# A change to a kernel

A Trainium2 kernel in raw Bass. Each change is traced through the code before it is run; then its result is given, and at the end why.

## The inputs

From the reference program:

~~~python
kernel_name = 'mk_flamingo_gated_d2_seqx_r4_5b1e0a'
~~~

The reference program's inputs, by name, type and shape:

~~~text
x: float32 [32, 256, 256]
ctx_1024: float32 [32, 120, 256]
g_xattn: float32 [2]
g_ffn: float32 [2]
L0_xattn_Wq: float32 [256, 256]
L0_xattn_Wkv: float32 [256, 512]
L0_xattn_Wo: float32 [256, 256]
L0_xattn_bo: float32 [256]
L0_ffn_w_router: float32 [8, 256]
L0_ffn_w1: float32 [8, 256, 352]
L0_ffn_w2: float32 [8, 352, 256]
L0_ffn_w3: float32 [8, 256, 352]
L1_xattn_qln_g: float32 [256]
L1_xattn_qln_b: float32 [256]
L1_xattn_kvln_g: float32 [256]
L1_xattn_kvln_b: float32 [256]
L1_xattn_Wq: float32 [256, 256]
L1_xattn_Wk: float32 [256, 256]
L1_xattn_Wv: float32 [256, 256]
L1_xattn_Wg: float32 [256, 256]
L1_xattn_bg: float32 [256]
L1_xattn_Wo: float32 [256, 256]
L1_ffn_w1: float32 [1024, 256]
L1_ffn_conv_w: float32 [1024, 1, 3]
L1_ffn_conv_b: float32 [1024]
L1_ffn_w2: float32 [256, 1024]
~~~

## The kernel

This version passes the check below. Parts that the changes do not touch are left out, as marked.

~~~python
from contextlib import ExitStack
import numpy as np
import concourse.bass as bass
from concourse import mybir
ALU = mybir.AluOpType
ACT = mybir.ActivationFunctionType
F32 = mybir.dt.float32
BF16 = mybir.dt.bfloat16
AX_X = mybir.AxisListType.X
P = 128
B, N, D = 32, 256, 256
S = 120
H = 16
HD = D // H
NT = N // P
KC = D // P
NP = H // 2
SCALE = float(HD) ** -0.5
# ... lines 19 to 21 left out
        self.n, self.half, self.par = n, half, par
    def back(self, k):
        if isinstance(self.n, int) and self.n < k:
            return None
        return Batch(self.n - k, self.half - (k + 1 - self.par) // 2, (self.par - k) % 2)
class Signal:
    def __init__(self, sem, steps):
        self.sem, self.steps = sem, steps.split()
        assert len(set(self.steps)) == len(self.steps)
    def wait(self, eng, batch, step):
        if batch is not None:
            eng.wait_ge(self.sem, batch.n * len(self.steps) + self.steps.index(step) + 1)
# ... lines 34 to 51 left out
def attention(nc, sem, a, layer, src, dst, extra=None):
    first = layer == 0
    tag = f"a{layer}_"
    with ExitStack() as ctx:
        def sb(name, shape, dt):
            return ctx.enter_context(nc.sbuf_tensor(tag + name, shape, dt))
# ... lines 58 to 63 stand in the diff
            cos = sb("cos", [P, NT, D], F32)
            sin = sb("sin", [P, NT, D], F32)
            rc = sb("rc", [P, NT, D], F32)
            rs = sb("rs", [P, NT, D], F32)
            qf = sb("qf", [P, NT, D], F32)
            k_cos = sb("k_cos", [P, D], F32)
            k_sin = sb("k_sin", [P, D], F32)
            kf = sb("kf", [P, D], F32)
        else:
# ... lines 73 to 76 left out
            cg = sb("cg", [P, KC, S], F32)
            gate = sb("gate", [P, 2, NT, D], F32)
            og = sb("og", [P, NT, D], F32)
        pairmask = sb("pairmask", [P, 2], F32)
        onehot = sb("onehot", [P, H * S], F32)
        NS = NT if first else NT + 1
# ... lines 83 to 101 left out
        ca = sb("ca", [P, 2, KC, S], F32) if first else sb("ca", [P, 2, D], F32)
# ... lines 103 to 105 left out
        rstd = sb("rstd", [P, NS], F32)
        xn = sb("xn", [P, NT, D], F32)
        xt_hi, xt_lo = sb("xt_hi", [P, KC, N], BF16), sb("xt_lo", [P, KC, N], BF16)
        ct_hi, ct_lo = sb("ct_hi", [P, KC, S], BF16), sb("ct_lo", [P, KC, S], BF16)
        qx = sb("qx", [P, NT, NP, 96], BF16)
# ... lines 111 to 124 stand in the diff
        x1 = sb("x1", [P, 2, NT, D], F32)
        ps_t = psum("ps_t", [P, 512])
        ps_q = psum("ps_q", [P, 512])
        ps_kv = psum("ps_kv", [P, 512])
        ps_x = psum("ps_x", [P, 512])
        ps_s = psum("ps_s", [P, 2, 2, 512])
# ... lines 131 to 133 left out
        s_low = sem(tag + "low")
        x_ld = [sem(f"{tag}x_ld{i}") for i in range(2)]
        c_ld = [sem(f"{tag}c_ld{i}") for i in range(2)]
        r_ld = [sem(f"{tag}r_ld{i}") for i in range(2)]
        o_st = [sem(f"{tag}o_st{i}") for i in range(2)]
        s_half = sem(tag + "half")
        nv = Signal(sem(tag + "nv"), "stats0 stats1 mean0 mean1 norm0 norm1" if first else
# ... lines 141 to 155 stand in the diff
        tb = Signal(sem(tag + "tb"), "biased")
        x_t = src.rearrange("b (t p) d -> b p t d", p=P)
        out_t = dst.rearrange("b (t p) d -> b p t d", p=P)
        if first:
            res_t = x_t
# ... lines 161 to 172 left out
        consts = [(ident[:, :], a["ident"]), (pairmask[:, :], a["pairmask"]), (onehot[96:128, :], a["onehot"]),
                  (tg[:, :], a["gates"]), (bias[:, :], a["bo"] if first else a["bg"])]
        consts += [(cos[:, :, :], a["cos"]), (sin[:, :, :], a["sin"])] if first else [(affine[:, :], a["affine"])]
        N_CONST = 16 * len(consts)
        N_CONST_POOL = 5 if first else 9
# ... lines 178 to 187 left out
        def _(sp):
# ... lines 189 to 192 left out
            def begin(soon):
                p = soon.par
                nv.wait(sp, soon.back(2), "norm1")
                if soon.back(2) is not None:
                    sp.wait_ge(m_st[p], 16 * soon.half)
                    merged(sp, soon.back(2))
                sp.dma_start(xa[:, p, :, :], x_t[soon.n]).then_inc(x_ld[p], 16)
                sp.dma_start(where[:, p, :], places[soon.n]).then_inc(w_ld[p], 16)
            def step(soon, pre, front, back, tail):
                if soon is not None and not first:
                    begin(soon)
                if pre is not None:
                    p = pre.par
                    if first:
                        nv.wait(sp, pre.back(2), "norm1")
                        sp.dma_start(xa[:, p, :, :], x_t[pre.n]).then_inc(x_ld[p], 16)
                        ng.wait(sp, pre.back(2), "c_lo")
                        sp.dma_start(ca[:, p, :, :], a["ctxT"][pre.n]).then_inc(c_ld[p], 16)
                    else:
                        nv.wait(sp, pre.back(2), "norm2")
                        sp.dma_start(ca[0:S, p, :], a["ctx"][pre.n]).then_inc(c_ld[p], 16)
                        merged(sp, pre)
                        sp.dma_start(res_t[pre.n], xa[:, p, :, :]).then_inc(m_st[p], 16)
                if back is not None:
# ... lines 217 to 220 left out
                if tail is not None:
                    store(tail.back(1))
            def store(done):
                if done is not None:
# ... lines 225 to 233 left out
        def _(gp):
            nc.gpsimd.memset(half[:, :], -0.5).then_inc(s_low, 1)
            nc.gpsimd.memset(oneeps[:, :], 1.0).then_inc(s_low, 1)
            nc.gpsimd.memset(eps[:, :], EPS).then_inc(s_low, 1)
            gp.wait_ge(s_low, 3)
            if not first:
                nc.gpsimd.memset(oneeps[:, 0:NT], 1.0 + EPS).then_inc(s_low, 1)
# ... lines 241 to 248 stand in the diff
            gp.wait_ge(s_const, N_CONST)
            for _name, at, hi, lo in weights:
                nc.gpsimd.tensor_tensor(lo[:, :, :].rearrange("p k n -> p (k n)"), stage[:, at:at + KC * hi.shape[2]],
# ... lines 252 to 262 stand in the diff
                    nc.gpsimd.tensor_tensor(ve[:, :], mv[:, :, 1], eps[:, :], ALU.add).then_inc(ng.sem, 1)
                else:
                    nc.gpsimd.tensor_tensor(ve[:, :], mv[:, :, 1], oneeps[:, :], ALU.mult).then_inc(ng.sem, 1)
                    ng.wait(gp, pre, "var0")
                    nc.gpsimd.tensor_tensor(ve[:, :], ve[:, :], eps[:, :], ALU.add).then_inc(ng.sem, 1)
                ng.wait(gp, pre, "var")
                nv.wait(gp, pre.back(1), "norm1" if first else "norm2")
                nc.gpsimd.tensor_tensor(rstd[:, :], ve[:, :], half[:, :], ALU.pow).then_inc(ng.sem, 1)
            def context_low(pre):
                na.wait(gp, pre, "c_hi")
                fe.wait(gp, pre.back(1), "kv")
                nc.gpsimd.tensor_tensor(ct_lo[:, :, :], ca[:, pre.par, :, :], ct_hi[:, :, :],
                                        ALU.subtract).then_inc(ng.sem, 1)
            def add_bias(tail):
                gp.wait_ge(r_ld[tail.par], 16 * (tail.half + 1))
                tv.wait(gp, tail.back(1), "sum")
                nc.gpsimd.tensor_tensor(xb[:, :, :], xr[:, tail.par, :, :], bias[:, :].unsqueeze(1).to_broadcast([P, NT, D]),
                                        ALU.add).then_inc(tb.sem, 1)
            def gather(b, k):
                if b.back(2) is not None:
# ... lines 283 to 288 left out
                nc.gpsimd.tensor_tensor(pace[:, :], half[:, 0:1], half[:, 0:1], ALU.mult).then_inc(gd.sem, 1)
                for t in range(NT):
                    at = 2 * t + k
                    nc.gpsimd.indirect_dma_start(xa[:, b.par, t, :], None, y_rows[:, :],
                                                 bass.IndirectOffsetOnAxis(ap=where[:, b.par, at:at + 1], axis=0),
                                                 compute_op=ALU.add).then_inc(y_ld[k][t][b.par], 16)
# ... lines 295 to 315 stand in the diff
            act.wait_ge(s_const, N_CONST)
            act.wait_ge(s_w, 48)
            nc.scalar.activation(identb[:, :], ident[:, :], ACT.Copy).then_inc(s_set, 1)
            for par in range(2):
                nc.scalar.activation(k2[96:128, par, :, :].rearrange("p h s -> p (h s)"), onehot[96:128, :], ACT.Copy).then_inc(s_set, 1)
            nc.scalar.activation(tg[:, :], tg[:, :], ACT.Tanh).then_inc(s_set, 1)
            if first:
                act.wait_ge(s_set, 4)
                nc.scalar.activation(bias[:, :], bias[:, :], ACT.Copy, scale=tg[:, 0:1]).then_inc(s_set, 1)
            else:
                nc.scalar.activation(bias_hi[:, :], bias[:, :], ACT.Copy).then_inc(s_set, 1)
            for _name, at, hi, _lo in weights:
                ins = nc.scalar.activation(hi[:, :, :].rearrange("p k n -> p (k n)"), stage[:, at:at + KC * hi.shape[2]], ACT.Copy)
            ins.then_inc(s_set, 1)
            act.wait_ge(s_low, N_CONST_POOL)
            def step(soon, pre, front, back, tail):
                n, f, b, t = pre is not None, front is not None, back is not None, tail is not None
# ... lines 333 to 343 stand in the diff
                    for c in range(KC):
                        nc.scalar.activation(ct_hi[:, c, :], ps_kv[:, c * S:(c + 1) * S], ACT.Identity,
                                             bias=affine[:, 3 * KC + c:3 * KC + c + 1],
                                             scale=affine[:, 2 * KC + c:2 * KC + c + 1]).then_inc(fa.sem, 1)
                if t:
                    te.wait(act, tail, "oT")
                    te.wait(act, tail.back(1), "proj")
                    nc.scalar.activation(ot_hi[:, :, :].rearrange("p k n -> p (k n)"), ps_t[:, :], ACT.Copy).then_inc(ta.sem, 1)
                if f:
# ... lines 353 to 355 left out
                    if first:
                        nc.scalar.activation(xt_hi[:, :, :].rearrange("p k n -> p (k n)"), ps_q[:, :], ACT.Copy).then_inc(fa.sem, 1)
                    else:
                        for c in range(KC):
                            nc.scalar.activation(xt_hi[:, c, :], ps_q[:, c * N:(c + 1) * N], ACT.Identity,
# ... lines 361 to 367 stand in the diff
                    fe.wait(act, front.back(1), "kT")
                    nc.scalar.activation(kx[0:S, :, 0:32], (kf[0:S, :] if first else ps_kv[0:S, 0:D]).rearrange("p (c d) -> p c d", d=32),
                                         ACT.Copy).then_inc(fa.sem, 1)
                def maxima():
                    be.wait(act, back, "mT")
                    bv.wait(act, back.back(1), "m_all")
                    nc.scalar.activation(mt[:, :], ps_t[0:2 * H, 0:N // 2].bitcast(BF16), ACT.Copy).then_inc(ba.sem, 1)
# ... lines 375 to 380 left out
                if n and first:
                    act.wait_ge(c_ld[pre.par], 16 * (pre.half + 1))
                    ng.wait(act, pre.back(1), "c_lo")
                    fe.wait(act, pre.back(1), "kv")
                    nc.scalar.activation(ct_hi[:, :, :], ca[:, pre.par, :, :], ACT.Copy).then_inc(na.sem, 1)
                def queries():
                    if first:
                        fv.wait(act, front, "q_rot")
# ... lines 389 to 393 left out
                    nc.scalar.activation(qx[:, :, :, 0:32], q_src, ACT.Copy).then_inc(fa.sem, 1)
# ... lines 395 to 402 left out
                if f and not first:
                        fe.wait(act, front, "g")
                        bv.wait(act, front.back(2), "gated")
                        nc.scalar.activation(gate[:, p, :, :].rearrange("p t d -> p (t d)"), ps_x[:, :], ACT.Tanh, scale=0.5).then_inc(fa.sem, 1)
# ... lines 407 to 409 left out
                if f:
                    fe.wait(act, front, "kT")
                    be.wait(act, front.back(2), "sc3")
                    nc.scalar.activation(k2[0:96, p, :, :].rearrange("p (c j) s -> p c j s", j=2)[:, :, 0, :],
                                         ps_t[0:96, 0:NP * S // 2].bitcast(BF16).rearrange("p (c s) -> p c s", s=S),
                                         ACT.Copy, scale=pairmask[0:96, 0:1]).then_inc(fa.sem, 1)
                    fe.wait(act, front, "qTa")
                    nc.scalar.activation(q2[0:96, p, 0:4, :].rearrange("p c n -> p (c n)"), ps_x[0:96, :].bitcast(BF16), ACT.Copy).then_inc(fa.sem, 1)
            staged(nc.scalar, step)
        @block.vector
        def _(dve):
            dve.wait_ge(s_const, N_CONST)
            dve.wait_ge(s_set, 4)
            dve.wait_ge(s_low, N_CONST_POOL)
            if not first:
                nc.vector.tensor_scalar(half_tg[:, :], tg[:, 2:3], 0.5, None, ALU.mult).then_inc(s_half, 1)
                dve.wait_ge(s_half, 1)
            def rope(dst_c, dst_s, src, table_c, table_s, meanwhile=lambda: None):
                nc.vector.tensor_tensor(dst_c, src, table_c, ALU.mult).then_inc(fv.sem, 1)
                sv = src.rearrange("p (h j d) -> p h j d", j=2, d=HD // 2)
                dv = dst_s.rearrange("p (h j d) -> p h j d", j=2, d=HD // 2)
                tv_ = table_s.rearrange("p (h j d) -> p h j d", j=2, d=HD // 2)
                meanwhile()
                for j in range(2):
                    nc.vector.tensor_tensor(dv[:, :, j, :], sv[:, :, 1 - j, :], tv_[:, :, j, :], ALU.mult).then_inc(fv.sem, 1)
            def statistics(pre):
                p = pre.par
                if first:
                    dve.wait_ge(x_ld[p], 16 * (pre.half + 1))
                else:
                    merged(dve, pre)
                for t in range(NT):
                    nc.vector.bn_stats(stats[:, t, :], xa[:, p, t, :]).then_inc(nv.sem, 1)
                if not first:
                    dve.wait_ge(c_ld[p], 16 * (pre.half + 1))
                    nc.vector.bn_stats(stats[0:S, NT, :], ca[0:S, p, :]).then_inc(nv.sem, 1)
                ng.wait(dve, pre.back(1), "rstd")
                nv.wait(dve, pre, "stats1" if first else "stats2")
                nc.vector.memset(tick[:, :], 0.0)
                for t in range(NT):
                    nc.vector.bn_aggr(mv[:, t, :], stats[:, t, :]).then_inc(nv.sem, 1)
                if not first:
                    nc.vector.bn_aggr(mv[0:S, NT, :], stats[0:S, NT, :]).then_inc(nv.sem, 1)
            def normalise(pre):
                p = pre.par
                ng.wait(dve, pre, "rstd")
                fe.wait(dve, pre.back(1), "xT")
                for t in range(NT):
                    nc.vector.tensor_scalar(xn[:, t, :], xa[:, p, t, :], mv[:, t, 0:1], rstd[:, t:t + 1],
                                            ALU.subtract, ALU.mult).then_inc(nv.sem, 1)
                if not first:
                    nc.vector.tensor_scalar(cn[0:S, :], ca[0:S, p, :], mv[0:S, NT, 0:1], rstd[0:S, NT:NT + 1],
                                            ALU.subtract, ALU.mult).then_inc(nv.sem, 1)
            def scaled(front, full, lo, hi, ps, n, at, last):
                for c in range(KC):
                    nc.vector.tensor_scalar(full[:, c, :], ps[:, c * n:(c + 1) * n], affine[:, at + c:at + c + 1],
                                            affine[:, at + KC + c:at + KC + c + 1], ALU.mult, ALU.add).then_inc(fv.sem, 1)
                fv.wait(dve, front, last)
                nc.vector.tensor_tensor(lo[:, :, :], full[:, :, :], hi[:, :, :], ALU.subtract).then_inc(fv.sem, 1)
            def step(soon, pre, front, back, tail):
                n, f, b, t = pre is not None, front is not None, back is not None, tail is not None
                def top(g):
                    be.wait(dve, back, f"ms{g}")
# ... lines 473 to 483 stand in the diff
                        tb.wait(dve, tail, "biased")
                    else:
                        dve.wait_ge(r_ld[tail.par], 16 * (tail.half + 1))
                    if tail.back(2) is not None:
                        dve.wait_ge(o_st[tail.par], 16 * tail.half)
# ... lines 489 to 494 stand in the diff
                    top(1)
                if f and not first:
                    fa.wait(dve, front, "c_hi")
                    fe.wait(dve, front.back(1), "kv")
                    scaled(front, cg, ct_lo, ct_hi, ps_kv, S, 2 * KC, "cg1")
                if t:
                    ta.wait(dve, tail, "o_hi")
                    te.wait(dve, tail.back(1), "proj")
                    nc.vector.tensor_tensor(ot_lo[:, :, :].rearrange("p k n -> p (k n)"), ps_t[:, :],
                                            ot_hi[:, :, :].rearrange("p k n -> p (k n)"), ALU.subtract).then_inc(tv.sem, 1)
                if f:
                    p = front.par
                    fa.wait(dve, front, "x_hi")
                    fe.wait(dve, front.back(1), "q" if first else "g")
                    if first:
                        nc.vector.tensor_tensor(xt_lo[:, :, :].rearrange("p k n -> p (k n)"), ps_q[:, :],
                                                xt_hi[:, :, :].rearrange("p k n -> p (k n)"), ALU.subtract).then_inc(fv.sem, 1)
                    else:
                        scaled(front, xg, xt_lo, xt_hi, ps_q, N, 0, "xg1")
                def spread_maxima():
                    if b:
                        ba.wait(dve, back, "mT")
                        be.wait(dve, back.back(2), "sc3")
# ... lines 518 to 535 stand in the diff
                    bv.wait(dve, back, "top3")
                    be.wait(dve, back.back(1), "mT")
                    nc.vector.tensor_copy(mx[:, :, 0:H], mneg[:, :, :]).then_inc(bv.sem, 1)
                    bv.wait(dve, back, "m_hi")
                    nc.vector.tensor_tensor(mx[:, :, H:2 * H], mneg[:, :, :], mx[:, :, 0:H], ALU.subtract).then_inc(bv.sem, 1)
                if f:
# ... lines 542 to 548 left out
                if f:
                    if first:
                        fv.wait(dve, front, "q_sin1")
                        fa.wait(dve, front.back(1), "q_hi")
                        nc.vector.tensor_tensor(qf[:, :, :], rc[:, :, :], rs[:, :, :], ALU.add).then_inc(fv.sem, 1)
                if t:
                    finish()
                if f:
                    fa.wait(dve, front, "k_hi")
                    fe.wait(dve, front.back(1), "kT")
                    nc.vector.tensor_copy(kx[0:S, :, 64:96], kx[0:S, :, 0:32]).then_inc(fv.sem, 1)
                    nc.vector.tensor_tensor(kx[0:S, :, 32:64], (kf[0:S, :] if first else ps_kv[0:S, 0:D]).rearrange("p (c d) -> p c d", d=32),
                                            kx[0:S, :, 0:32], ALU.subtract).then_inc(fv.sem, 1)
                    fa.wait(dve, front, "q_hi")
                    q_src = qf[:, :, :].rearrange("p t (c d) -> p t c d", d=32) if first else ps_q[:, :].rearrange("p (t c d) -> p t c d", t=NT, d=32)
# ... lines 564 to 596 stand in the diff
        @block.tensor
        def _(pe):
            pe.wait_ge(s_set, 6)
            pe.wait_ge(s_low, N_LOW)
            def product(dst, terms):
                for n, (l, r) in enumerate(terms):
                    last = nc.tensor.matmul(dst, l, r, start=(n == 0), stop=(n == len(terms) - 1))
                return last
# ... lines 605 to 607 left out
            def transposed(ps, rows_):
                for c in range(KC):
                    for t in range(NT):
                        last = nc.tensor.transpose(ps[:, c * N + t * P:c * N + (t + 1) * P], rows_[:, t, c * P:(c + 1) * P], ident[:, :])
                return last
            def step(soon, pre, front, back, tail):
                f, b = front is not None, back is not None
                def max_scores(g):
                    t = g // 2
# ... lines 617 to 624 stand in the diff
                        c = 4 * (g % 2) + j
                        last = nc.tensor.matmul(ps_s[:, g % 2, j // 2, (j % 2) * 2 * S:(j % 2 + 1) * 2 * S],
                                                q2[0:96, back.par, c, t * P:(t + 1) * P],
                                                k2[0:96, back.par, 2 * c:2 * c + 2, :].rearrange("p j s -> p (j s)"),
                                                start=True, stop=True)
                    last.then_inc(be.sem, 1)
                def scores(g):
                    if g == 0:
                        bv.wait(pe, back, "m_all")
                    if g >= 2:
                        ba.wait(pe, back, f"exp{g - 2}")
                    for j in range(4):
                        h = 4 * g + j
                        last = nc.tensor.matmul(ps_s[0:S, g % 2, j // 2, (j % 2) * N:(j % 2 + 1) * N],
                                                k2[:, back.par, h, :], q2[:, back.par, h // 2, :], start=True, stop=True)
                    last.then_inc(be.sem, 1)
# ... lines 641 to 646 left out
                def project_context():
                    if first:
                        na.wait(pe, front, "c_hi")
                        ng.wait(pe, front, "c_lo")
                    else:
                        fa.wait(pe, front, "c_hi")
# ... lines 653 to 658 stand in the diff
                if f and not first:
                    nv.wait(pe, front, "norm2")
                    fv.wait(pe, front.back(1), "q2b")
                    for c in range(KC):
                        last = nc.tensor.transpose(ps_kv[:, c * S:(c + 1) * S], cn[0:S, c * P:(c + 1) * P], ident[0:S, 0:S])
                    last.then_inc(fe.sem, 1)
                if tail is not None:
                    bv.wait(pe, tail, "o" if first else "gated")
                    if f:
                        fa.wait(pe, front.back(1), "k2a")
                        fv.wait(pe, front.back(1), "k2b")
                    transposed(ps_t, of if first else og).then_inc(te.sem, 1)
                if f:
                    nv.wait(pe, front, "norm1")
                    fv.wait(pe, front.back(1), "q_sin1" if first else "q_lo")
# ... lines 674 to 677 left out
                if f:
                    project_context()
                    fa.wait(pe, front, "x_hi")
                    fv.wait(pe, front, "x_lo")
                    for t in range(NT):
                        last = product(ps_q[:, t * D:(t + 1) * D],
                                       split_terms(xt_hi, xt_lo, slice(t * P, (t + 1) * P), wq_hi, wq_lo))
                    last.then_inc(fe.sem, 1)
                if b:
                    bv.wait(pe, back, "m_lo")
                    if tail is not None:
                        ta.wait(pe, tail, "o_hi")
                        tv.wait(pe, tail, "o_lo")
                    for t in range(NT):
                        last = nc.tensor.transpose(ps_t[0:2 * H, t * P // 2:(t + 1) * P // 2].bitcast(BF16), mx[:, t, :], identb[:, :])
                    last.then_inc(be.sem, 1)
                if tail is not None:
                    ta.wait(pe, tail, "o_hi")
                    tv.wait(pe, tail, "o_lo")
                    if f:
                        fa.wait(pe, front.back(1), "q2a")
                    for t in range(NT):
                        last = product(ps_x[:, t * D:(t + 1) * D],
                                       split_terms(ot_hi, ot_lo, slice(t * P, (t + 1) * P), wo_hi, wo_lo))
                    last.then_inc(te.sem, 1)
# ... lines 703 to 705 left out
                if f:
                    if not first:
                        if tail is not None:
                            tv.wait(pe, tail, "sum")
                        fa.wait(pe, front.back(1), "q2a")
                        for t in range(NT):
                            last = product(ps_x[:, t * D:(t + 1) * D],
                                           split_terms(xt_hi, xt_lo, slice(t * P, (t + 1) * P), wq_hi, wq_lo, D)
                                           + bias_terms)
                        last.then_inc(fe.sem, 1)
                    fv.wait(pe, front, "k_lo")
                    if b:
                        ba.wait(pe, back, "mT")
                    for c in range(NP):
                        last = nc.tensor.transpose(ps_t[0:96, c * S // 2:(c + 1) * S // 2].bitcast(BF16), kx[0:S, c, :], identb[0:S, 0:S])
# ... lines 721 to 724 left out
                if f:
                    fv.wait(pe, front, "q_lo")
                    queries_transposed(ps_kv, NP // 2)
                    if not first:
                        fa.wait(pe, front, "gate")
                    elif tail is not None:
# ... lines 731 to 750 stand in the diff
ROWS = 256
ROOM = B * N + ROWS
SPARE = 7 * ROWS
TILES = 2 * B * N // ROWS + E_ALL - 1
WIDE = 272
def experts(nc, sem, a, src, sent, back_rows, places):
# ... lines 757 to 764 left out
    with ExitStack() as ctx:
        def sb(name, shape, dt):
            return ctx.enter_context(nc.sbuf_tensor("e_" + name, shape, dt))
# ... lines 768 to 770 left out
        ident = sb("ident", [P, P], F32)
# ... lines 772 to 802 left out
        rstd = sb("rstd", [P, T], F32)
# ... lines 804 to 826 left out
        after = sb("after", [1, TILES, E], F32)
# ... lines 828 to 840 left out
        h_hi = h[:, :, :, :].bitcast(BF16).rearrange("p s c (n two) -> p s c n two", two=2)[:, :, :, :, 1]
# ... lines 842 to 851 left out
        s_low = sem("e_low")
# ... lines 853 to 859 left out
        rg = Signal(sem("e_rg"), "var rstd")
        rc = Signal(sem("e_rc"), "col1")
        re_ = Signal(sem("e_re"), "xT0 xT1 logit0 xT2 logit1 xT3 logit2 logit3 rank")
        ra = Signal(sem("e_ra"), "xf0 xf1 xf2 xf3 exp")
# ... lines 864 to 879 left out
        consts = [(ident[:, :], a["ident"]), (tg[:, :], a["gates"]), (numbers[:, :], a["numbers"]), (bases[:, :], a["bases"]), (ends[:, :], a["ends"]),
# ... lines 881 to 887 left out
        def _(sp):
# ... lines 889 to 894 left out
            def load_piece(i):
                if i >= 2:
                    sp.wait_ge(s_low, i - 1)
# ... lines 898 to 942 left out
        def _(gp):
# ... lines 944 to 949 left out
            def norms(g):
                nv.wait(gp, g, "mean")
                nc.gpsimd.tensor_tensor(ve[:, :], mv[:, :, 1], eps[:, :], ALU.add).then_inc(rg.sem, 1)
                rg.wait(gp, g, "var")
                nv.wait(gp, g.back(1), "norm")
                nc.gpsimd.tensor_tensor(rstd[:, :], ve[:, :], half[:, :], ALU.pow).then_inc(rg.sem, 1)
# ... lines 956 to 967 left out
            norms(groups[0])
            for g in groups:
                if g.n + 1 < GR:
                    norms(groups[g.n + 1])
# ... lines 972 to 982 left out
            for b in tiles:
                for c, _at, k in CH:
                    mh.wait(gp, b, f"h{c}")
                    md.wait(gp, b.back(2), "down")
                    nc.gpsimd.tensor_tensor(h_lo[0:k, b.par, c, :], h[0:k, b.par, c, :], h_hi[0:k, b.par, c, :],
                                            ALU.subtract).then_inc(mg.sem, 1)
        @block.scalar
        def _(act):
            act.wait_ge(s_const, N_CONST)
            nc.scalar.activation(tg[:, :], tg[:, :], ACT.Tanh).then_inc(s_act, 1)
            nc.scalar.activation(below[:, :], below_f[:, :], ACT.Copy).then_inc(s_act, 1)
            def high(i):
                act.wait_ge(s_w[i % 2], 16 * (i // 2 + 1))
                nc.scalar.activation(pieces[i][1], w_f[i % 2][:, 0:pieces[i][3]], ACT.Copy).then_inc(s_hi, 1)
            for g in groups:
                for q in range(PAIRS):
# ... lines 999 to 1003 left out
                    nc.scalar.activation(xf[:, q % 2, :, :].rearrange("p k n -> p (k n)"), ps_t[:, q % 2, :], ACT.Copy).then_inc(ra.sem, 1)
# ... lines 1005 to 1009 left out
            def rows_high(b):
                ue.wait(act, b, "xT")
                me.wait(act, b.back(2), "up2")
                nc.scalar.activation(xt_hi[:, b.par, :, :].rearrange("p k n -> p (k n)"), ps_t[:, b.par, :], ACT.Copy).then_inc(ua.sem, 1)
# ... lines 1014 to 1035 left out
        def _(dve):
# ... lines 1037 to 1041 left out
            def statistics(g):
                dve.wait_ge(x_ld[g.par], 16 * (g.n // 2 + 1))
                for t in range(T):
                    last = nc.vector.bn_stats(stats[:, t, :], xa[:, g.par, t, :])
                last.then_inc(nv.sem, 1)
                rg.wait(dve, g.back(1), "rstd")
                nv.wait(dve, g, "stats")
                nc.vector.memset(tick[:, :], 0.0)
                for t in range(T):
                    last = nc.vector.bn_aggr(mv[:, t, :], stats[:, t, :])
                last.then_inc(nv.sem, 1)
            def normalise(g):
                rg.wait(dve, g, "rstd")
# ... lines 1055 to 1061 left out
            def rank(g):
# ... lines 1063 to 1076 left out
                ra.wait(dve, g.back(1), "exp")
                nc.vector.tensor_tensor(drop[:, :, :], top[:, :, :], top[:, :, 0:1].to_broadcast([P, T, E]), ALU.subtract).then_inc(rv.sem, 1)
                rv.wait(dve, g, "whichf")
                for k in range(2):
                    nc.vector.tensor_tensor(is_k[:, k, :, :], numbers[:, :].unsqueeze(1).to_broadcast([P, T, E]),
                                            whichf[:, :, k:k + 1].to_broadcast([P, T, E]), ALU.is_equal).then_inc(rv.sem, 1)
                rv.wait(dve, g, "is1")
                re_.wait(dve, g.back(1), "rank")
                nc.vector.tensor_tensor(both[:, :, :], is_k[:, 0, :, :], is_k[:, 1, :, :], ALU.add).then_inc(rv.sem, 1)
            def gate(g):
                ra.wait(dve, g, "exp")
                nc.vector.tensor_reduce(total[:, :], ex[:, :, :], AX_X, ALU.add).then_inc(rv.sem, 1)
                rv.wait(dve, g, "total")
                nc.vector.reciprocal(rec[:, :], total[:, :]).then_inc(rv.sem, 1)
                rv.wait(dve, g, "rec")
                rc.wait(dve, g.back(2), "col1")
                nc.vector.scalar_tensor_tensor(pair[:, g.par, :, :], ex[:, :, 0:2], tg[:, 1:2], rec[:, :].unsqueeze(2).to_broadcast([P, T, 2]),
                                               ALU.mult, ALU.mult).then_inc(rv.sem, 1)
                rv.wait(dve, g, "pair")
                nc.vector.tensor_copy(xn[:, g.n % 3, :, D:D + 1], pair[:, g.par, :, 0:1]).then_inc(rv.sem, 1)
            def slots(g):
                re_.wait(dve, g, "rank")
                nc.vector.tensor_tensor(place[:, :, :], ps_y[:, 1, 0:T * E].rearrange("p (t e) -> p t e", e=E),
                                        bases[:, :].unsqueeze(1).to_broadcast([P, T, E]), ALU.add).then_inc(rv.sem, 1)
                rv.wait(dve, g, "place")
                for k in range(2):
                    nc.vector.tensor_tensor(found[:, :, k, :], is_k[:, k, :, :], place[:, :, :], ALU.mult).then_inc(rv.sem, 1)
                rv.wait(dve, g, "found1")
                nc.vector.tensor_reduce(slotf[:, g.n, :, :], found[:, :, :, :], AX_X, ALU.add).then_inc(rv.sem, 1)
# ... lines 1106 to 1110 left out
                nc.vector.tensor_reduce(more[:, :], both[:, :, :].rearrange("p t e -> p e t"), AX_X, ALU.add).then_inc(rv.sem, 1)
                rv.wait(dve, g, "more")
                nc.vector.tensor_tensor(seen[:, :], seen[:, :], more[:, :], ALU.add).then_inc(rv.sem, 1)
            def low(i):
                dve.wait_ge(s_hi, i + 1)
                nc.vector.tensor_tensor(pieces[i][2], w_f[i % 2][:, 0:pieces[i][3]], pieces[i][1], ALU.subtract).then_inc(s_low, 1)
# ... lines 1117 to 1178 left out
        def _(pe):
# ... lines 1180 to 1182 left out
            def product(to, terms):
                for i, (left, right) in enumerate(terms):
                    last = nc.tensor.matmul(to, left, right, start=(i == 0), stop=(i == len(terms) - 1))
                return last
# ... lines 1187 to 1241 left out
            def down(b, e):
                mg.wait(pe, b, f"lo{C - 1}")
                my.wait(pe, b.back(2), "y1")
                for t in range(NT):
                    tok = slice(t * P, (t + 1) * P)
# ... lines 1247 to 1263 left out
def ternary_ffn(nc, sem, a, src, dst):
# ... lines 1265 to 1269 left out
    with ExitStack() as ctx:
        def sb(name, shape, dt):
            return ctx.enter_context(nc.sbuf_tensor("f_" + name, shape, dt))
        def psum(name, shape):
            return ctx.enter_context(nc.psum_tensor("f_" + name, shape, F32))
        ident = sb("ident", [P, P], F32)
# ... lines 1276 to 1293 left out
        rstd = sb("rstd", [P, NT], F32)
# ... lines 1295 to 1322 left out
        ps_s = psum("ps_s", [P, 512])
# ... lines 1324 to 1331 left out
        fv = Signal(sem("f_fv"), "stats0 stats1 mean0 mean1 norm0 norm1 amax clip rec scale inv xm0 xm1 xq")
        fg = Signal(sem("f_fg"), "var rstd")
        fe = Signal(sem("f_fe"), "qt inv")
        fa = Signal(sem("f_fa"), "qt inv")
# ... lines 1336 to 1340 left out
        te = Signal(sem("f_te"), "max scale y")
# ... lines 1342 to 1592 left out
        def sem(name):
            return ctx.enter_context(nc.semaphore(name))
# ... lines 1595 to 1623 left out
    first = (np.arange(P) % 32 < 16).astype(f)
# ... lines 1625 to 1631 left out
        "ident": np.eye(P, dtype=f), "cos": tile(cos), "sin": tile(sin),
# ... lines 1633 to 1668 left out
~~~

## The check

Each version is built for the chip and then run in the instruction-level simulator with its race detector on. The run must end, and the outputs must be finite and agree with the reference within bounds. A version can fail by a data race, a semaphore race, a deadlock, NaN or inf, wrong values, a read of memory that it has not written, or a refusal by the build. The simulator fills memory that was never written with NaN and refuses most reads of bytes that still belong to an earlier tile.

## Change 1, to the kernel above

~~~diff
--- before.py
+++ after.py
@@ -58,6 +58,8 @@
         def psum(name, shape):
             return ctx.enter_context(nc.psum_tensor(tag + name, shape, F32))
         QW = D if first else 2 * D
+        VW = 32
+        GH = P // VW
         ident = sb("ident", [P, P], F32)
         identb = sb("identb", [P, P], BF16)
         if first:
@@ -111,14 +113,12 @@
         kx = sb("kx", [P, NP, 96], BF16)
         q2 = sb("q2", [P, 2, NP, N], BF16)
         k2 = sb("k2", [P, 2, H, S], BF16)
-        v_hi = sb("v_hi", [P, 2, H, HD + 1], BF16)
-        v_lo = sb("v_lo", [P, 2, H, HD + 1], BF16)
+        v1 = sb("v1", [P, 2, H, VW], F32)
         mneg = sb("mneg", [P, NT, H], F32)
         mx = sb("mx", [P, NT, 2 * H], BF16)
         mt = sb("mt", [2 * H, N], BF16)
         probs = sb("probs", [P, H, N], F32)
-        p_hi = probs[:, :, :].bitcast(BF16).rearrange("p h (n two) -> p h n two", two=2)[:, :, :, 1]
-        p_lo = sb("p_lo", [P, H, N], BF16)
+        raw = sb("raw", [P, H // GH, N], F32)
         rsum = sb("rsum", [P, NT, H], F32)
         of = sb("of", [P, NT, D], F32)
         ot_hi, ot_lo = sb("ot_hi", [P, KC, N], BF16), sb("ot_lo", [P, KC, N], BF16)
@@ -141,15 +141,14 @@
                     "stats0 stats1 stats2 mean0 mean1 mean2 norm0 norm1 norm2")
         na = Signal(sem(tag + "na"), "c_hi")
         ng = Signal(sem(tag + "ng"), "var rstd c_lo" if first else "var0 var rstd")
-        fv = Signal(sem(tag + "fv"), "x_lo v_lo k_cos k_sin0 k_sin1 k_rot q_cos q_sin0 q_sin1 q_rot k_dup k_lo q_dup q_lo q2b k2b" if first else
-                    "cg0 cg1 c_lo xg0 xg1 x_lo v_lo k_dup k_lo q_dup q_lo q2b k2b")
-        fa = Signal(sem(tag + "fa"), "x_hi v_hi k_hi q_hi k2a q2a" if first else "c_hi0 c_hi x_hi0 x_hi v_hi k_hi q_hi gate k2a q2a")
+        fv = Signal(sem(tag + "fv"), "x_lo k_cos k_sin0 k_sin1 k_rot q_cos q_sin0 q_sin1 q_rot k_dup k_lo q_dup q_lo q2b k2b" if first else
+                    "cg0 cg1 c_lo xg0 xg1 x_lo k_dup k_lo q_dup q_lo q2b k2b")
+        fa = Signal(sem(tag + "fa"), "x_hi v k_hi q_hi k2a q2a" if first else "c_hi0 c_hi x_hi0 x_hi v k_hi q_hi gate k2a q2a")
         fe = Signal(sem(tag + "fe"), "xT kv q kT qTb qTa" if first else "cT xT kv q g kT qTb qTa")
-        bv = Signal(sem(tag + "bv"), "top0 top1 top2 top3 m_hi m_lo m_all plo1 plo3 recip o" if first else
-                    "top0 top1 top2 top3 m_hi m_lo m_all plo1 plo3 recip o gated")
-        ba = Signal(sem(tag + "ba"), "mT exp0 exp1 exp2 exp3")
-        bg = Signal(sem(tag + "bg"), "plo0 plo2")
-        be = Signal(sem(tag + "be"), "ms0 ms1 ms2 ms3 mT sc0 sc1 sc2 sc3 pv")
+        bv = Signal(sem(tag + "bv"), "top0 top1 top2 top3 m_hi m_lo m_all recip o" if first else
+                    "top0 top1 top2 top3 m_hi m_lo m_all recip o gated")
+        ba = Signal(sem(tag + "ba"), "mT exp0 exp1 exp2 exp3 raw")
+        be = Signal(sem(tag + "be"), "ms0 ms1 ms2 ms3 mT sc0 sc1 sc2 sc3 pv turned")
         tv = Signal(sem(tag + "tv"), "o_lo sum")
         ta = Signal(sem(tag + "ta"), "o_hi")
         te = Signal(sem(tag + "te"), "oT proj")
@@ -241,8 +240,9 @@
                 nc.gpsimd.memset(eps[:, 0:NT], EPS * EPS).then_inc(s_low, 1)
                 nc.gpsimd.memset(mv[:, :, :], 1.0).then_inc(s_low, 1)
                 nc.gpsimd.memset(ones_row[:, :], 1.0).then_inc(s_low, 1)
-            nc.gpsimd.memset(v_hi[:, :, :, :], 1.0).then_inc(s_low, 1)
-            nc.gpsimd.memset(v_lo[:, :, :, :], 0.0).then_inc(s_low, 1)
+            nc.gpsimd.memset(v1[:, :, :, :], 0.0).then_inc(s_low, 1)
+            gp.wait_ge(s_low, N_CONST_POOL - 1)
+            nc.gpsimd.memset(v1[:, :, :, HD:HD + 1], 1.0).then_inc(s_low, 1)
             gp.wait_ge(s_low, N_CONST_POOL)
             gp.wait_ge(s_set, 6)
             gp.wait_ge(s_w, 48)
@@ -252,11 +252,6 @@
                                         hi[:, :, :].rearrange("p k n -> p (k n)"), ALU.subtract).then_inc(s_low, 1)
             if not first:
                 nc.gpsimd.tensor_tensor(bias_lo[:, :], bias[:, :], bias_hi[:, :], ALU.subtract).then_inc(s_low, 1)
-            def low_part(back, g):
-                ba.wait(gp, back, f"exp{g}")
-                be.wait(gp, back.back(1), "pv")
-                hs = slice(4 * g, 4 * g + 4)
-                nc.gpsimd.tensor_tensor(p_lo[0:S, hs, :], probs[0:S, hs, :], p_hi[0:S, hs, :], ALU.subtract).then_inc(bg.sem, 1)
             def norms(pre):
                 nv.wait(gp, pre, "mean1" if first else "mean2")
                 if first:
@@ -295,21 +290,16 @@
             def step(soon, pre, front, back, tail):
                 if tail is not None and first:
                     add_bias(tail)
-                if pre is not None:
-                    norms(pre)
+                if pre is not None and first:
+                    context_low(pre)
                 if soon is not None and not first:
                     gp.wait_ge(x_ld[soon.par], 16 * (soon.half + 1))
                     gp.wait_ge(w_ld[soon.par], 16 * (soon.half + 1))
                     gather(soon, 0)
-                if back is not None:
-                    low_part(back, 0)
-                if back is not None:
-                    low_part(back, 2)
-                if pre is not None and first:
-                    context_low(pre)
-                if soon is not None and not first:
                     merged(gp, soon, 0)
                     gather(soon, 1)
+                if pre is not None:
+                    norms(pre)
             staged(nc.gpsimd, step)
         @block.scalar
         def _(act):
@@ -333,11 +323,14 @@
                 def exps(g):
                     be.wait(act, back, f"sc{g}")
                     be.wait(act, back.back(1), "pv")
-                    if g == 0:
-                        bg.wait(act, back.back(1), "plo2")
                     nc.scalar.activation(probs[0:S, 4 * g:4 * g + 4, :].rearrange("p h n -> p (h n)"),
                                          ps_s[0:S, g % 2, :, :].rearrange("p a n -> p (a n)"),
                                          ACT.Exp, scale=SCALE).then_inc(ba.sem, 1)
+                if t:
+                    be.wait(act, tail, "pv")
+                    be.wait(act, tail.back(1), "turned")
+                    nc.scalar.activation(raw[:, :, :].rearrange("p g n -> p (g n)"), ps_s[:, 0, :, :].rearrange("p a n -> p (a n)"),
+                                         ACT.Copy).then_inc(ba.sem, 1)
                 if f and not first:
                     fe.wait(act, front, "cT")
                     fe.wait(act, front.back(1), "kv")
@@ -361,7 +354,7 @@
                                                  bias=affine[:, KC + c:KC + c + 1], scale=affine[:, c:c + 1]).then_inc(fa.sem, 1)
                     fe.wait(act, front, "kv")
                     be.wait(act, front.back(2), "pv")
-                    nc.scalar.activation(v_hi[0:S, p, :, 0:HD], ps_kv[0:S, D:2 * D].rearrange("p (h d) -> p h d", d=HD), ACT.Copy).then_inc(fa.sem, 1)
+                    nc.scalar.activation(v1[0:S, p, :, 0:HD], ps_kv[0:S, D:2 * D].rearrange("p (h d) -> p h d", d=HD), ACT.Copy).then_inc(fa.sem, 1)
                 def keys():
                     if first:
                         fv.wait(act, front, "k_rot")
@@ -473,11 +466,19 @@
                     nc.vector.tensor_reduce(mneg[:, g // 2, 8 * (g % 2):8 * (g % 2) + 8].rearrange("p (a h) -> p a h", a=2),
                                             ps_s[:, g % 2, :, 0:4 * S].rearrange("p a (h s) -> p a h s", s=S),
                                             AX_X, ALU.max, negate=True).then_inc(bv.sem, 1)
-                def low_part(g):
-                    ba.wait(dve, back, f"exp{g}")
-                    be.wait(dve, back.back(1), "pv")
-                    hs = slice(4 * g, 4 * g + 4)
-                    nc.vector.tensor_tensor(p_lo[0:S, hs, :], probs[0:S, hs, :], p_hi[0:S, hs, :], ALU.subtract).then_inc(bv.sem, 1)
+                def divided():
+                    be.wait(dve, tail, "turned")
+                    sums = ps_s[:, 1, :, :].rearrange("p t (h e) -> p t h e", e=VW)
+                    nc.vector.reciprocal(rsum[:, :, :], sums[:, :, :, HD]).then_inc(bv.sem, 1)
+                    bv.wait(dve, tail, "recip")
+                    te.wait(dve, tail.back(1), "oT")
+                    nc.vector.tensor_tensor(of[:, :, :].rearrange("p t (h d) -> p t h d", d=HD), sums[:, :, :, 0:HD],
+                                            rsum[:, :, :].unsqueeze(3).to_broadcast([P, NT, H, HD]), ALU.mult).then_inc(bv.sem, 1)
+                    if not first:
+                        fa.wait(dve, tail, "gate")
+                        bv.wait(dve, tail, "o")
+                        nc.vector.scalar_tensor_tensor(og[:, :, :].rearrange("p t d -> p (t d)"), gate[:, tail.par, :, :].rearrange("p t d -> p (t d)"), 1.0,
+                                                       of[:, :, :].rearrange("p t d -> p (t d)"), ALU.add, ALU.mult).then_inc(bv.sem, 1)
                 def finish():
                     te.wait(dve, tail, "proj")
                     if first:
@@ -489,6 +490,8 @@
                     nc.vector.scalar_tensor_tensor(x1[:, tail.par, :, :].rearrange("p t d -> p (t d)"), ps_x[:, :], tg[:, 0:1] if first else half_tg[:, 0:1],
                                                    (xb[:, :, :] if first else xr[:, tail.par, :, :]).rearrange("p t d -> p (t d)"),
                                                    ALU.mult, ALU.add).then_inc(tv.sem, 1)
+                if t:
+                    divided()
                 if b:
                     bv.wait(dve, back.back(1), "m_lo")
                     top(0)
@@ -518,18 +521,13 @@
                         nc.vector.tensor_copy(q2[96:128, back.par, :, :], mt[:, :].unsqueeze(1).to_broadcast([2 * H, NP, N])).then_inc(bv.sem, 1)
                 def values_keys():
                     fe.wait(dve, front, "kv")
-                    fa.wait(dve, front, "v_hi" if first else "k_hi")
-                    be.wait(dve, front.back(2), "pv")
-                    nc.vector.tensor_tensor(v_lo[0:S, p, :, 0:HD], ps_kv[0:S, D:2 * D].rearrange("p (h d) -> p h d", d=HD),
-                                            v_hi[0:S, p, :, 0:HD], ALU.subtract).then_inc(fv.sem, 1)
+                    fa.wait(dve, front, "v" if first else "k_hi")
                     if first:
                         rope(k_cos[0:S, :], k_sin[0:S, :], ps_kv[0:S, 0:D], cos[0:S, 0, :], sin[0:S, 0, :],
                              spread_maxima)
                         fv.wait(dve, front, "k_sin1")
                         fa.wait(dve, front.back(1), "k_hi")
                         nc.vector.tensor_tensor(kf[0:S, :], k_cos[0:S, :], k_sin[0:S, :], ALU.add).then_inc(fv.sem, 1)
-                if n:
-                    statistics(pre)
                 if b:
                     top(2)
                     top(3)
@@ -564,33 +562,18 @@
                     nc.vector.tensor_copy(qx[:, :, :, 32:64], qx[:, :, :, 0:32]).then_inc(fv.sem, 1)
                     nc.vector.tensor_tensor(qx[:, :, :, 64:96], q_src,
                                             qx[:, :, :, 0:32], ALU.subtract).then_inc(fv.sem, 1)
-                if b:
-                    low_part(1)
                 if f:
                     fe.wait(dve, front, "qTb")
                     be.wait(dve, front.back(2), "sc3")
                     nc.vector.tensor_copy(q2[0:96, p, 4:8, :].rearrange("p c n -> p (c n)"), ps_kv[0:96, :].bitcast(BF16)).then_inc(fv.sem, 1)
-                if b:
-                    low_part(3)
                 if f:
                     fe.wait(dve, front, "kT")
                     fa.wait(dve, front, "k2a")
                     nc.vector.tensor_scalar(k2[0:96, p, :, :].rearrange("p (c j) s -> p c j s", j=2)[:, :, 1, :],
                                             ps_t[0:96, 0:NP * S // 2].bitcast(BF16).rearrange("p (c s) -> p c s", s=S),
                                             pairmask[0:96, 1:2], None, ALU.mult).then_inc(fv.sem, 1)
-                if b:
-                    be.wait(dve, back, "pv")
-                    nc.vector.reciprocal(rsum[:, :, :], ps_s[:, 0, :, 0:H * (HD + 1)].rearrange("p t (h e) -> p t h e", e=HD + 1)[:, :, :, HD]).then_inc(bv.sem, 1)
-                    bv.wait(dve, back, "recip")
-                    te.wait(dve, back.back(1), "oT")
-                    nc.vector.tensor_tensor(of[:, :, :].rearrange("p t (h d) -> p t h d", d=HD),
-                                            ps_s[:, 0, :, 0:H * (HD + 1)].rearrange("p t (h e) -> p t h e", e=HD + 1)[:, :, :, 0:HD],
-                                            rsum[:, :, :].unsqueeze(3).to_broadcast([P, NT, H, HD]), ALU.mult).then_inc(bv.sem, 1)
-                    if not first:
-                        fa.wait(dve, back, "gate")
-                        bv.wait(dve, back, "o")
-                        nc.vector.scalar_tensor_tensor(og[:, :, :].rearrange("p t d -> p (t d)"), gate[:, back.par, :, :].rearrange("p t d -> p (t d)"), 1.0,
-                                                       of[:, :, :].rearrange("p t d -> p (t d)"), ALU.add, ALU.mult).then_inc(bv.sem, 1)
+                if n:
+                    statistics(pre)
                 if n:
                     normalise(pre)
             staged(nc.vector, step)
@@ -617,8 +600,10 @@
                     if g < 2:
                         fa.wait(pe, back, "q2a")
                         fv.wait(pe, back, "k2b")
-                        bv.wait(pe, back.back(1), "o")
-                        ba.wait(pe, back.back(1), "exp3")
+                        if g == 0:
+                            ba.wait(pe, back.back(1), "raw")
+                        else:
+                            bv.wait(pe, back.back(1), "o")
                     else:
                         bv.wait(pe, back, f"top{g - 2}")
                     for j in range(4):
@@ -653,6 +638,12 @@
                         fv.wait(pe, front, "c_lo")
                     fv.wait(pe, front.back(1), "q2b")
                     product(ps_kv[0:S, :], split_terms(ct_hi, ct_lo, slice(0, S), wkv_hi, wkv_lo, 0, 2 * D)).then_inc(fe.sem, 1)
+                if tail is not None:
+                    ba.wait(pe, tail, "raw")
+                    for t in range(NT):
+                        for g in range(H // GH):
+                            last = nc.tensor.transpose(ps_s[:, 1, t, g * P:(g + 1) * P], raw[:, g, t * P:(t + 1) * P], ident[:, :])
+                    last.then_inc(be.sem, 1)
                 if b:
                     max_scores(0)
                     max_scores(1)
@@ -731,20 +722,13 @@
                         tv.wait(pe, tail, "sum")
                     queries_transposed(ps_x, 0)
                 if b:
-                    for g in range(4):
-                        if g == 0:
-                            ba.wait(pe, back, "exp2")
-                        if g % 2 == 0:
-                            bg.wait(pe, back, f"plo{g}")
-                        else:
-                            bv.wait(pe, back, f"plo{g}")
-                        for t in range(NT):
-                            tok = slice(t * P, (t + 1) * P)
-                            for h in range(4 * g, 4 * g + 4):
-                                last = product(ps_s[:, 0, t, h * (HD + 1):(h + 1) * (HD + 1)],
-                                               [(p_hi[0:S, h, tok], v_hi[0:S, back.par, h, :]),
-                                                (p_hi[0:S, h, tok], v_lo[0:S, back.par, h, :]),
-                                                (p_lo[0:S, h, tok], v_hi[0:S, back.par, h, :])])
+                    fa.wait(pe, back, "v")
+                    ba.wait(pe, back, "exp2")
+                    for g in range(H // GH):
+                        ba.wait(pe, back, f"exp{g}")
+                        for j in range(GH):
+                            last = nc.tensor.matmul(ps_s[j * VW:(j + 1) * VW, 0, g // 2, (g % 2) * N:(g % 2 + 1) * N],
+                                                    v1[0:S, back.par, GH * g + j, :], probs[0:S, GH * g + j, :], start=True, stop=True)
                     last.then_inc(be.sem, 1)
             staged(nc.tensor, step)
 E_ALL = 8
~~~

### Trace

1. The hunks in order.
 - Names: `VW = 32`, `GH = 4`.
 - Buffers: `v_hi`, `v_lo` and `p_lo` go; `v1` [P,2,16,32] F32 and `raw` [P,4,256] F32 arrive.
 - Signals: `fv` loses v_lo; `fa` renames v_hi to v; `bv` loses plo1 and plo3; `ba` gains raw; `be` gains turned; `bg` goes. `ng` stands as context, unaltered.
 - Pool start: two memsets of `v1` replace the two of `v_hi` and `v_lo`.
 - Pool: `low_part` goes. In `step`, `context_low(pre)` moves up and `norms(pre)` moves to the end.
 - ScalarE: `exps` loses its bg wait; a copy of `ps_s[:, 0]` into `raw` is added; `v1` is written instead of `v_hi`.
 - VectorE: `divided()` at the step start for `tail` replaces the division at the step end for `back`; v_lo and low parts go; `statistics(pre)` moves to the end.
 - TensorE: `max_scores` waits change; transposes of `raw` into `ps_s[:, 1]` are added; the PV matmuls become fp32 with 32-column tiles.

2. Space. Removed per partition: `v_hi` and `v_lo` are 2·16·17·2 = 1088 bytes each, 2176 together, and `p_lo` is 16·256·2 = 8192. Added: `v1` 2·16·32·4 = 4096 and `raw` 4·256·4 = 4096. The total falls by 2176 bytes.

3. Memset counts. With `first`, the Pool increments are three, then `v1` zero, then `v1` one: 5 = `N_CONST_POOL`. Without it, three plus `oneeps`, `eps`, `mv` and `ones_row` make 7, then two make 9. `gp.wait_ge(s_low, N_CONST_POOL - 1)` is 4 or 8, met only once the zero memset is complete, so the memset of column HD lands after it. ScalarE waits for `N_CONST_POOL` before writing columns 0:HD.

4. PV matmuls. Is the output legal and fully written? `ps_s[j*32:(j+1)*32, 0, g//2, (g%2)*256 ...]` starts at partitions 0, 32, 64 and 96, with 256 fp32 inside one bank. For g = 0 the four j fill the four quadrants of bank 0, columns 0:256; g = 1 fills columns 256:512; g = 2 and 3 fill the next bank. `start=True` for g = 1 clears bits and not data, which the Trainium skill's page on PSUM states, and no group accumulates further. Both operands are F32, K = 120, M = 32. `v1` columns 17 to 31 hold zeros from the memset, so every word of the 128 partitions is defined.

5. PV ordering. Slot 0 last held sc2; `ba.wait(pe, back, "exp2")` covers its reader. Each `exp{g}` wait covers the heads 4g to 4g+3 of `probs`. `fa.wait(pe, back, "v")` covers `v1`. The rewrite of `v1` waits `be.wait(act, front.back(2), "pv")`, and the rewrite of `probs` waits pv of `back.back(1)`.

6. The `raw` chain. ScalarE waits pv of `tail`, and turned of `tail.back(1)` before overwriting `raw`. TensorE waits raw, then transposes `raw[:, g, t*128:...]` into `ps_s[:, 1, t, g*128:...]`; column g·128 + j·32 + e is head 4g + j, element e, as `sums` reads it with e = 32. exp3 precedes raw on the same ScalarE semaphore, so slot 1 is free. VectorE waits turned. Then `max_scores(0)` waits raw, and `max_scores(1)` waits o, which `divided` emits. Each bank has one owner at a time.

7. Sequence against names, for each altered signal, since `Signal.wait` uses only the position of a name.
 - `be`: turned of batch n comes in the step where n is tail, ahead of ms0 of n+1: matches.
 - `ba`: raw of n precedes mT of n+1, because the copy stands at the start of the ScalarE step: matches.
 - `bv`: `divided()` comes before `top(0)`, so recip, o and gated close batch n before top0 of n+1: matches.
 - `fv`: with v_lo removed from list and code, x_lo is followed by k_cos or k_dup: matches.
 - `gate`: its rewrite waits gated of `front.back(2)`, which is tail, emitted early by VectorE in the same step; its own chain needs only raw, early on ScalarE. No cycle.

8. The reordered Pool step needs the same test, because `ng` was not edited: `"var rstd c_lo" if first else "var0 var rstd"`. With `first`, are the increments still in that order? The new step runs `context_low(pre)` first, whose subtract ends `.then_inc(ng.sem, 1)`. Then `norms(pre)` runs, with one increment for `ve` and one for `rstd`. The real order is c_lo, var, rstd.

9. By hand for batch 0 of layer 0. The ct_lo subtract takes `ng` to 1, the `ve` add to 2, the `pow` into `rstd` to 3. `ng.wait(gp, pre, "var")` waits for 0·3 + 0 + 1 = 1. That value is there after c_lo, before the add has completed. So `pow`, which reads `ve`, is not ordered after the add that writes `ve` by any semaphore. Both are Pool instructions; the Bass rules call for same-engine waits often, and Pool issue order is not completion.

10. The cross-engine side is plainer. `normalise` has `ng.wait(dve, pre, "rstd")`, which waits for 0·3 + 1 + 1 = 2. That is met when the `ve` add completes. The `tensor_scalar` into `xn` then reads `rstd[:, t:t + 1]` while the `pow` on Pool is still to write it. Does another wait close it? The only other wait in `normalise` is `fe.wait(dve, pre.back(1), "xT")`, which is about `xn`'s earlier reader. `statistics` waits `ng` for `pre.back(1)`, an older value. Nothing orders that read after that write.

11. A middle batch, n = 5: c_lo makes 16, var 17, rstd 18. VectorE waits for 17, again one increment short. The last, n = 31: c_lo 94, var 95, rstd 96; VectorE waits for 95. The fault recurs every trip. The c_lo waits at 3n + 3 are merely late, with no cycle seen: `norms` needs only VectorE's means, and `statistics` needs nothing from the same batch's `ng`.

12. With `first` false, `context_low` is not called, so var0, var and rstd keep their places. The gated layer is untouched by this fault.

13. Weighing. On batch 0 `rstd` holds unwritten memory when VectorE is let through, so NaN or an unwritten read could also follow. They are consequences of the same unordered pair, and the Pool pair on `ve` is met earlier still. A semaphore race does not fit: all `ng` increments come from one engine in one order, only under the wrong names. The forecast is that the race detector will report a data race in the first attention layer, on `ve` or `rstd`.

Verdict before the run: it fails with a data race (chance of passing: 3 in 100).

### Result

The version read memory that it had not written, or went out of bounds.

~~~text
RuntimeError: Attempt to read data for sbuf tensor a0_rstd (id: 39) accessed memory that's uninitialized
~~~

## Trying a fix

Steps 8 to 10 found this fault. The tensor `a0_rstd` is layer 0's `rstd`, which `normalise` reads after waiting `ng` for 2, a count met before the first `pow`. The names must follow the emission order; renaming keeps the new Pool order. No other printed signal shows the slip.

~~~diff
--- before.py
+++ after.py
@@ -141,5 +141,5 @@
                     "stats0 stats1 stats2 mean0 mean1 mean2 norm0 norm1 norm2")
         na = Signal(sem(tag + "na"), "c_hi")
-        ng = Signal(sem(tag + "ng"), "var rstd c_lo" if first else "var0 var rstd")
+        ng = Signal(sem(tag + "ng"), "c_lo var rstd" if first else "var0 var rstd")
         fv = Signal(sem(tag + "fv"), "x_lo k_cos k_sin0 k_sin1 k_rot q_cos q_sin0 q_sin1 q_rot k_dup k_lo q_dup q_lo q2b k2b" if first else
                     "cg0 cg1 c_lo xg0 xg1 x_lo k_dup k_lo q_dup q_lo q2b k2b")
~~~

For batch n of layer 0, c_lo is now 3n + 1, var 3n + 2 and rstd 3n + 3, so `pow` follows the add and `normalise` follows `pow`. Three increments per batch remain and space is unchanged. The c_lo waits become earlier but still count the subtract, and no cycle appears. The main risk is a second fault in the new division or PV path that the early stop hid; its printed waits look complete, so a pass is likely. Chance of passing: 87 in 100.

The patched version passed the check.

The run confirms that matching `ng` to the new order is enough for this check, so the second fault that the forecast allowed for did not show. It does not show which instruction made the unwritten read: the message names only `a0_rstd`, and `normalise` is the likely reader. The patch cures the fault, adds no wait and keeps the moved Pool step. It settles nothing about the chip.

## Why change 1 failed

The deciding rule is in the code of `Signal.wait`: a name stands for its place in the list, so the list has to follow the order of increments. Before the change, `norms(pre)` ran ahead of `context_low(pre)`, as `"var rstd c_lo"` says.

On a chip. The engines synchronize only through semaphores, as the Trainium skill's architecture page states, so VectorE may use a stale or arbitrary `rstd`. That is not run.

The trace in hindsight. Steps 8 to 10 reached the cause; step 13 misjudged what would be reported. It said "`rstd` holds unwritten memory when VectorE is let through" and then ranked the unwritten read behind a data race, assuming without a check that the race detector would speak first.

The printed check says that never-written memory is filled with NaN and lists an unwritten read as a failure. The only printed write of `rstd` in layer 0 is the `pow`, whose increment comes after the one that frees VectorE. This outcome could have been foreseen as a likely one.

The Pool pair on `ve` is a second pair left without a semaphore between write and read. The message does not report it; in the patched version var waits for 3n + 2, which the add itself supplies. The counts in step 11, 16, 17, 18 for n = 5 and 94, 95, 96 for n = 31, recount correctly. Its remark that `norms` "needs only VectorE's means" is too narrow: `norms` also waits for norm1 of `pre.back(1)` before the `pow`. That is an increment for an earlier batch, so it makes no cycle. Step 7 is too narrow in the same way where it says that the gated chain "needs only raw": `divided` also waits turned and gate of `tail`, and oT of `tail.back(1)`.

To carry over. When blocks that increment one step-list semaphore are reordered, compare the list with the new order of increments. If a wait then passes one step early, check on the first trip whether the buffer has any earlier write, since an unwritten read may be reported instead of a race.
